# A change to a kernel

A Trainium2 kernel in raw Bass. Each change is traced through the code before it is run; then its result is given, and at the end why.

## The inputs

The reference program's inputs, by name, type and shape:

~~~text
L0_attn_x: float32 [4, 512, 128]
L0_attn_norm_w: float32 [128]
L0_attn_Wq: float32 [128, 128]
L0_attn_Wk: float32 [128, 128]
L0_attn_Wv: float32 [128, 128]
L0_attn_Wbeta: float32 [8, 128]
L0_attn_bbeta: float32 [8]
L0_attn_Wig: float32 [8, 128]
L0_attn_big: float32 [8]
L0_attn_Wog: float32 [8, 128]
L0_attn_bog: float32 [8]
L0_attn_Wout: float32 [128, 128]
L0_attn_bout: float32 [128]
L0_ffn_weight: float32 [128, 128]
L0_ffn_aux_weight1: float32 [128, 128]
L0_ffn_aux_weight2: float32 [128, 128]
L0_ffn_bias: float32 [128]
L1_attn_weight: float32 [2048, 128]
L1_ffn_router_w: float32 [128, 8]
L1_ffn_router_b: float32 [8]
L1_ffn_w1: float32 [8, 128, 512]
L1_ffn_b1: float32 [8, 512]
L1_ffn_w2: float32 [8, 512, 128]
L1_ffn_b2: float32 [8, 128]
L1_ffn_game_emb: float32 [8, 128]
L2_attn_w_qkv: float32 [128, 384]
L2_attn_wo: float32 [128, 128]
L2_attn_lambda_q1: float32 [8]
L2_attn_lambda_q2: float32 [8]
L2_attn_lambda_k1: float32 [8]
L2_attn_lambda_k2: float32 [8]
L2_attn_norm_w: float32 [16, 8]
L2_ffn_router_w: float32 [8, 128]
L2_ffn_w1: float32 [8, 128, 512]
L2_ffn_w2: float32 [8, 512, 128]
L3_attn_Wq: float32 [128, 128]
L3_attn_Wk: float32 [128, 128]
L3_attn_Wv: float32 [128, 128]
L3_attn_norm_w: float32 [8, 16]
L3_attn_Wo: float32 [128, 128]
L3_attn_bo: float32 [128]
L3_attn_diff_weight: float32 []
L3_ffn_gate_w: float32 [128, 8]
L3_ffn_w1: float32 [8, 128, 64]
L3_ffn_w2: float32 [8, 64, 128]
L3_ffn_w3: float32 [8, 128, 64]
~~~

## The kernel

This version passes the check below. Parts that the changes do not touch are left out, as marked.

~~~python
from contextlib import ExitStack
import numpy as np
import concourse.bass as bass
from concourse import mybir
F32 = mybir.dt.float32
I32 = mybir.dt.int32
U32 = mybir.dt.uint32
BF16 = mybir.dt.bfloat16
ALU = mybir.AluOpType
ACT = mybir.ActivationFunctionType
AX = mybir.AxisListType.X
P = 128
B, L, C = 4, 512, 128
# ... lines 14 to 18 left out
IT = HI // P
# ... lines 20 to 27 left out
        self.sem = ctx.enter_context(nc.semaphore(name))
        self.start = 0
    def at(self, n):
        return n + self.start
# ... lines 32 to 69 left out
def build(nc, a, out, upto=12, start=0):
    with ExitStack() as ctx:
# ... lines 72 to 79 left out
        k.routes = routed.get(start)
        k.load()
        for n in range(start, upto):
            k.gla_follows, k.last = n == 0, n == upto - 1
            k.routes = routed.get(n + 1) if n + 1 < upto else None
# ... lines 85 to 88 left out
class Kernel:
    def __init__(self, nc, ctx, a, out):
# ... lines 91 to 103 left out
        self.psum = ctx.enter_context(nc.psum_tensor("psum", [P, 8, 512], F32))
# ... lines 105 to 115 left out
        self.routes = None
# ... lines 117 to 133 left out
        names = "fresh stats moments variance root shift rows rows_act turned ready".split()
# ... lines 135 to 225 left out
        S = self.norm
# ... lines 227 to 232 left out
        S = self.norm
# ... lines 234 to 238 left out
        S = self.norm
# ... lines 240 to 261 left out
    def unread(self, pe, bank, n):
        for _ in range(n):
            pe.matmul(self.banks[bank].rearrange("p (m t) -> p m t", t=P), self.UPTOB[:],
                      self.identb[:].unsqueeze(1).broadcast_to([P, 4, P]), start=True, stop=True)
    def score_ahead(self, pe, done=None, batches=range(B)):
        if not self.routes:
            return
        S, banks = self.ahead, self.banks
        def scores(b):
            pe.wait_ge(S["columns"].sem, S["columns"].at(b + 1))
            for t in range(b * TB, (b + 1) * TB):
                last = pe.matmul(banks[2][:, t * E:(t + 1) * E], self.nT[:, t * P:(t + 1) * P],
                                 self.centred[:, self.routes - 1, :], start=True, stop=True)
# ... lines 275 to 287 left out
    def take_ahead(self, act, b):
        if not self.routes:
            return
        S = self.ahead
        act.wait_ge(S["turned"].sem, S["turned"].at(b + 1))
        act.activation(self.nT[:, b * L:(b + 1) * L], self.banks[b % 2], ACT.Copy).then_inc(S["columns"].sem, 1)
    def ahead_passed(self):
        if self.routes:
# ... lines 296 to 298 left out
        S, rs = self.norm, self.rs
# ... lines 300 to 305 left out
        S, rs = self.norm, self.rs
# ... lines 307 to 314 left out
        S = self.norm
# ... lines 316 to 319 left out
        S, rs = self.norm, self.rs
# ... lines 321 to 334 left out
        S, rs = self.norm, self.rs
# ... lines 336 to 340 left out
        S = self.norm
# ... lines 342 to 350 left out
        S = self.norm
# ... lines 352 to 356 left out
        S = self.norm
# ... lines 358 to 363 left out
        S = self.norm
# ... lines 365 to 369 left out
    def ffn0(self):
# ... lines 371 to 391 left out
        fresh = self.norm["fresh"]
        with nc.Block() as block:
# ... lines 394 to 401 left out
            def _(pe):
# ... lines 403 to 421 left out
                self.score_ahead(pe, fresh)
            @block.vector
            def _(dve):
# ... lines 425 to 435 left out
                for b in range(B):
                    dve.wait_ge(tanhed.sem, tanhed.at(b + 1))
                    s = slice(b * TB, (b + 1) * TB)
                    dve.scalar_tensor_tensor(out=X[:, s, :], in0=y[:, s, :], scalar=0.5, in1=X[:, s, :],
                                             op0=ALU.mult, op1=ALU.add).then_inc(fresh.sem, 1)
                    if b:
                        dve.wait_ge(fresh.sem, fresh.at(b))
                        self.moments(dve, b - 1)
                dve.wait_ge(fresh.sem, fresh.at(B))
# ... lines 445 to 460 left out
        fresh.passed(B)
# ... lines 462 to 476 left out
    def gla(self):
        nc, a, X, nT, banks, psum = self.nc, self.a, self.X, self.nT, self.banks, self.psum
# ... lines 479 to 519 left out
        M = sb("M", [P, B, C])
# ... lines 521 to 527 left out
        S = {n: self.semaphore_of(f"gla_{n}") for n in names + loop_names}
# ... lines 529 to 843 left out
    def moe(self, kind, half):
        nc, a, X, N, nT, rt, banks = self.nc, self.a, self.X, self.N, self.nT, self.rt, self.banks
        one, K = kind == 1, kind
        M = K * NT
        T, R = M, M + E - 1
# ... lines 849 to 852 left out
        IN_FLIGHT, OUT_FLIGHT = 6, 4
# ... lines 854 to 863 left out
        GT = sb("GT", [P, E, T])
# ... lines 865 to 870 left out
        PSUM = sb("PSUM", [P, M])
        PI = sb("PI", [P, 3, M], I32)
        PF = sb("PF", [P, 2, M])
        EQ = sb("EQ", [P, M, T], BF16)
        RHS = sb("RHS", [P, M, 2, T], BF16)
        OHS = sb("OHS", [P, M, P], BF16)
        LOW = sb("LOW", [P, T])
        SLOT = sb("SLOT", [P, 2, T])
        ROWS = sb("ROWS", [P, 2, T], I32)
# ... lines 880 to 892 left out
        XR = sb("XR", [P, T, P])
        XT = sb("XT", [P, XS, P])
        H = sb("H", [P, HS, IT * P])
        Y = sb("Y", [P, T, P])
# ... lines 897 to 919 left out
        fresh = self.norm["fresh"]
        names = ("chosen ranked placed spread inverted indexed experts tabled turned xt up gelu "
                 "down y copied stepped cleared chosen_t bias added mixed weighed constants").split()
        S = {n: self.semaphore_of(f"moe_{n}") for n in names}
# ... lines 924 to 927 left out
        scattered = [self.semaphore_of(f"moe_scattered{i}") for i in range(OUT_FLIGHT)]
        back = [self.semaphore_of(f"batch_in{b}") for b in range(B)]
        at = 0
        const = {}
        for name, n in (("over", T), ("tri", E * E), ("cols", P), ("tile", M), ("order", E), ("steps", R), ("row", 1)):
# ... lines 933 to 943 left out
        with nc.Block() as block:
            @block.sync
            def _(sp):
# ... lines 947 to 960 left out
                for i in range(OUT_FLIGHT):
                    sp.wait_ge(scattered[i].sem, scattered[i].at(16 * len(range(i, T, OUT_FLIGHT))))
                for b in range(B):
                    for k in range(K):
                        m = k * NT + b * TB
                        sp.dma_start(YB[k][:, b * TB:(b + 1) * TB, :],
                                     y_dram[m * P:(m + TB) * P].rearrange("(t p) c -> p t c", p=P)
                                     ).then_inc(back[b].sem, 16)
            @block.gpsimd
            def _(pool):
# ... lines 971 to 976 left out
                        pool.wait_ge(gathered[r % IN_FLIGHT].sem, gathered[r % IN_FLIGHT].at(16 * (r // IN_FLIGHT)))
                    pool.indirect_dma_start(XG[:, r % AHEAD, :], None, rows_dram,
                                            bass.IndirectOffsetOnAxis(ap=ROWS[:, 0, r:r + 1].bitcast(U32), axis=0)
                                            ).then_inc(gathered[r % IN_FLIGHT].sem, 16)
                def scatter(r):
                    pool.wait_ge(S["y"].sem, S["y"].at(r + E))
                    if r >= OUT_FLIGHT:
                        pool.wait_ge(scattered[r % OUT_FLIGHT].sem, scattered[r % OUT_FLIGHT].at(16 * (r // OUT_FLIGHT)))
                    pool.indirect_dma_start(y_dram, bass.IndirectOffsetOnAxis(ap=ROWS[:, 1, r:r + 1].bitcast(U32), axis=0),
                                            Y[:, r, :], None).then_inc(scattered[r % OUT_FLIGHT].sem, 16)
                if fix_now:
                    self.fill_fixed(pool, FIX)
                pool.memset(Y[:], 0.0).then_inc(S["cleared"].sem, 1)
                pool.wait_ge(S["cleared"].sem, S["cleared"].at(1))
                pool.wait_ge(stored.sem, stored.at(16 * B))
                pool.wait_ge(S["indexed"].sem, S["indexed"].at(1))
                for r in range(AHEAD):
                    gather(r)
                for r in range(T):
                    scatter(r)
                    if r + AHEAD < T:
                        gather(r + AHEAD)
            @block.tensor
            def _(pe):
                def turn(r):
                    pe.wait_ge(gathered[r % IN_FLIGHT].sem, gathered[r % IN_FLIGHT].at(16 * (r // IN_FLIGHT + 1)))
                    if r >= 2:
                        pe.wait_ge(S["xt"].sem, S["xt"].at(r - 1))
                    pe.transpose(turn_at(r), XG[:, r % AHEAD, :], self.ident[:]).then_inc(S["turned"].sem, 1)
                def up(r):
                    pe.wait_ge(S["stepped"].sem, S["stepped"].at(r + 1))
                    pe.wait_ge(S["copied"].sem, S["copied"].at(r + 1))
                    if r > UPS:
                        pe.wait_ge(S["gelu"].sem, S["gelu"].at(r - UPS))
                    for it in range(IT):
                        last = pe.matmul(up_banks[r % len(up_banks)][:, it * P:(it + 1) * P], W[:, r % DEEP, it * P:(it + 1) * P],
                                         XT[:, r % XS, :], start=True, stop=True)
                    last.then_inc(S["up"].sem, 1)
                def expert(r):
                    return pe.value_load(EIDI[0:1, r:r + 1], min_val=0, max_val=E - 1)
                def down(r, e):
                    if r == 0 and not_awaited:
                        pe.wait_ge(resident.sem, resident.at(16 * E))
                    pe.wait_ge(S["gelu"].sem, S["gelu"].at(r + 1))
                    if r >= 2:
                        pe.wait_ge(S["y"].sem, S["y"].at(r - 1))
                    for it in range(IT):
                        last = pe.matmul(down_at(r), H[:, r % HS, it * P:(it + 1) * P], DOWN[:, bass.ds(e, 1), it * P:(it + 1) * P].rearrange("p e n -> p (e n)"),
                                         start=(it == 0), stop=(it == IT - 1))
                    last.then_inc(S["down"].sem, 1)
                def bias(b):
                    if b == 0:
                        pe.wait_ge(S["chosen_t"].sem, S["chosen_t"].at(2))
                        pe.wait_ge(late.sem, late.at(16 * len(aux)))
                    if b:
                        pe.wait_ge(S["added"].sem, S["added"].at(b))
                    pe.matmul(banks[7], OHT[:], b2[:, b * L:(b + 1) * L], start=True, stop=True
                              ).then_inc(S["bias"].sem, 1)
                def unread(bank, n):
# ... lines 1036 to 1042 stand in the diff
                          ).then_inc(S["ranked"].sem, 1)
                if one:
                    pe.matmul(banks[7][:, 0:P], OH[:].rearrange("p e m -> p (e m)"), self.identb[:],
                              start=True, stop=True).then_inc(S["chosen_t"].sem, 1)
                pe.wait_ge(S["placed"].sem, S["placed"].at(1))
                for m in range(M):
                    pe.wait_ge(S["spread"].sem, S["spread"].at(m + 1))
# ... lines 1050 to 1055 stand in the diff
                turn(1)
                up(0)
                turn(2)
                turn(3)
                up(1)
                turn(4)
                for r in range(2, UPS):
                    up(r)
                for r in range(R):
                    if r + TURNS < T:
                        turn(r + TURNS)
                    if r + UPS < R:
                        up(r + UPS)
                    down(r, of)
                    if r + 1 < R:
# ... lines 1071 to 1083 stand in the diff
                best = rt[:, 2]
                self.norm_all_rows(act)
                if not one:
                    act.preload_act_table(ACT.Exp)
                    act.wait_ge(S["shifted"].sem, S["shifted"].at(1))
                    act.activation(rt[:, 1], rt[:, 0], ACT.Exp)
                    act.activation(best[:, :, 1], best[:, :, 0], ACT.Exp).then_inc(S["powered"].sem, 1)
                else:
                    act.wait_ge(S["chosen_t"].sem, S["chosen_t"].at(1))
                    act.activation(OHT[:], banks[7][:, 0:P], ACT.Copy).then_inc(S["chosen_t"].sem, 1)
                act.preload_act_table(ACT.Gelu)
                def copy_up(r):
                    e = act.value_load(EIDI[0:1, r:r + 1], min_val=0, max_val=E - 1)
                    if r >= DEEP:
                        act.wait_ge(S["up"].sem, S["up"].at(r - DEEP + 1))
                    act.activation(W[:, r % DEEP, :], UP[:, bass.ds(e, 1), :].rearrange("p e n -> p (e n)"), ACT.Copy
                                   ).then_inc(S["copied"].sem, 1)
                if not_awaited:
                    act.wait_ge(resident.sem, resident.at(16 * E))
                act.wait_ge(S["experts"].sem, S["experts"].at(1))
                for r in range(COPIED):
                    copy_up(r)
                for r in range(R):
                    act.wait_ge(S["up"].sem, S["up"].at(r + 1))
                    if r >= HS:
                        act.wait_ge(S["down"].sem, S["down"].at(r - HS + 1))
                    if one:
                        if r == 0:
                            act.wait_ge(S["tabled"].sem, S["tabled"].at(1))
                        for it in range(IT):
                            s = slice(it * P, (it + 1) * P)
                            last = act.activation(H[:, r % HS, s], up_banks[r % len(up_banks)][:, s], ACT.Gelu, bias=B1[:, r, it:it + 1])
                    else:
                        last = act.activation(H[:, r % HS, :], up_banks[r % len(up_banks)], ACT.Gelu)
                    last.then_inc(S["gelu"].sem, 1)
                    if r + COPIED < R:
                        copy_up(r + COPIED)
                act.preload_act_table(ACT.Sqrt)
                if not one:
                    for b in range(B):
                        act.wait_ge(back[b].sem, back[b].at(32))
                        if b == 0:
                            act.wait_ge(S["weighed"].sem, S["weighed"].at(1))
                        for t in range(b * TB, (b + 1) * TB):
                            last = act.activation(YB[1][:, t, :], YB[1][:, t, :], ACT.Copy, scale=CW[:, 1, t:t + 1])
                        last.then_inc(S["mixed"].sem, 1)
                        if b:
                            self.take_ahead(act, b - 1)
                    self.take_ahead(act, B - 1)
                else:
                    for b in range(B):
                        self.take_ahead(act, b)
            @block.vector
            def _(dve):
                ch = Chain(dve, S["step"])
                logits = rt[:, 4]
                v, e, best, tie = rt[:, 0], rt[:, 1], rt[:, 2], rt[:, 3]
                def over(col):
                    return col.unsqueeze(2).broadcast_to(s3)
# ... lines 1143 to 1185 left out
                ch.link(dve.tensor_tensor(EQ[:], PF[:, 0].unsqueeze(2).broadcast_to([P, M, T]),
                                          const["tile"].unsqueeze(1).broadcast_to([P, M, T]), ALU.is_equal))
                dve.tensor_tensor(RHS[:, :, 0, :], EQ[:], const["tile"].unsqueeze(2).broadcast_to([P, M, T]), ALU.mult)
# ... lines 1189 to 1194 left out
                ch.link(dve.tensor_copy(LOW[:], banks[2][:, T:2 * T]))
                ch.link(dve.scalar_tensor_tensor(out=d, in0=banks[2][:, 0:T], scalar=float(P), in1=LOW[:], op0=ALU.mult,
# ... lines 1197 to 1200 left out
                ch.link(dve.tensor_tensor(GT[:], FROM[:].unsqueeze(2).broadcast_to([P, E, T]),
                                          const["over"].unsqueeze(1).broadcast_to([P, E, T]), ALU.is_ge))
# ... lines 1203 to 1244 left out
                def tile(r):
                    return dve.value_load(TIDI[0:1, r:r + 1], min_val=0, max_val=T - 1)
# ... lines 1247 to 1249 left out
                def step(r):
                    t = tile(r)
                    dve.wait_ge(S["xt"].sem, S["xt"].at(min(r + 1, T)))
# ... lines 1253 to 1285 left out
                for r in range(R):
                    if r + TURNS < T:
# ... lines 1288 to 1295 left out
                for b in range(B):
                    t = slice(b * TB, (b + 1) * TB)
                    dve.wait_ge(back[b].sem, back[b].at(16 * K))
# ... lines 1299 to 1306 left out
                    ins.then_inc(fresh.sem, 1)
                    if b:
                        dve.wait_ge(fresh.sem, fresh.at(b))
                        self.moments(dve, b - 1)
                dve.wait_ge(fresh.sem, fresh.at(B))
# ... lines 1312 to 1320 left out
        for n in ("turned", "xt"):
            S[n].passed(T)
# ... lines 1323 to 1332 left out
        fresh.passed(B)
# ... lines 1334 to 1338 left out
        for i in range(IN_FLIGHT):
            gathered[i].passed(16 * len(range(i, T, IN_FLIGHT)))
        for i in range(OUT_FLIGHT):
            scattered[i].passed(16 * len(range(i, T, OUT_FLIGHT)))
        for b in range(B):
            back[b].passed(16 * K)
# ... lines 1345 to 1355 left out
    def ffn3(self):
# ... lines 1357 to 1373 left out
        S = {n: self.semaphore_of(f"f3_{n}") for n in "cols ct parts expand z tanh h".split()}
# ... lines 1375 to 1378 left out
        U = B * IT
        BANK_OF = (0, 1, 3, 2)
        counts = {}
        with nc.Block() as block:
# ... lines 1383 to 1397 left out
                if not kept:
                    self.fill_fixed(pool, FIX)
            @block.tensor
            def _(pe):
                def project(u):
                    b, it = divmod(u, IT)
                    if u >= 2:
                        pe.wait_ge(S["z"].sem, S["z"].at(u - 1))
                    for s in range(2):
                        last = pe.matmul(banks[4 + 2 * (u % 2) + s], self.f3w[:, s, it * P:(it + 1) * P],
                                         nT[:, b * L:(b + 1) * L], start=True, stop=True)
                    last.then_inc(S["proj"].sem, 1)
                def columns(b):
                    for j in range(TB):
                        last = pe.matmul(banks[BANK_OF[b]][0:3 * E, j * P:(j + 1) * P],
                                         PARTS[:, b * TB + j].rearrange("p k e -> p (k e)"), self.identb[:],
                                         start=True, stop=True)
                    last.then_inc(S["cols"].sem, 1)
                def expand(u):
                    b, it = divmod(u, IT)
                    if u < 2:
                        pe.wait_ge(S["ct"].sem, S["ct"].at(u + 1))
                    elif it == 0:
                        pe.wait_ge(S["ct"].sem, S["ct"].at(b + 1))
                    if u >= 2:
                        pe.wait_ge(S["spread"].sem, S["spread"].at(u - 1))
                    pe.matmul(banks[u % 2], SELB[:, it * P:(it + 1) * P], CT[:, b * L:(b + 1) * L],
                              start=True, stop=True).then_inc(S["expand"].sem, 1)
                def down(b, t):
                    out = banks[2 + (b + 1) % 2]
                    if t == 0:
                        pe.wait_ge(S["h"].sem, S["h"].at(IT * (b + 1)))
                        if b == 0:
                            pe.wait_ge(S["ct"].sem, S["ct"].at(B))
                        if b >= 2:
                            pe.wait_ge(S["x"].sem, S["x"].at(b - 1))
                    for it in range(IT):
                        last = pe.matmul(out[:, t * P:(t + 1) * P], hT[:, b % 2, it, t * P:(t + 1) * P],
                                         self.f3d[:, it, :], start=(it == 0), stop=(it == IT - 1))
                    last.then_inc(S["out"].sem, 1)
                if not kept:
                    pe.wait_ge(weights.sem, 48)
                    for s in range(2):
                        pe.matmul(banks[6 + s], self.CENTRE[:], self.f3w[:, s, :], start=True, stop=True
                                  ).then_inc(centre.sem, 1)
                    pe.wait_ge(centre.sem, centre.at(4))
                for u in range(2):
                    project(u)
                pe.wait_ge(S["parts"].sem, S["parts"].at(1))
                pe.wait_ge(S["constants"].sem, S["constants"].at(1))
                for b in range(B):
                    columns(b)
                for u in range(2):
                    expand(u)
                for u in range(U):
                    if u + 2 < U:
                        project(u + 2)
                        expand(u + 2)
                    if u >= IT:
# ... lines 1457 to 1462 stand in the diff
                act.preload_act_table(ACT.Exp)
                if not kept:
                    for s in range(2):
                        act.wait_ge(centre.sem, centre.at(2))
                        act.activation(self.f3w[:, s, :], banks[6 + s], ACT.Copy).then_inc(centre.sem, 1)
                act.wait_ge(S["shifted"].sem, S["shifted"].at(1))
                act.activation(rt[:, 1], rt[:, 0], ACT.Exp).then_inc(S["powered"].sem, 1)
                act.preload_act_table(ACT.Silu)
                def take(b):
                    act.wait_ge(S["cols"].sem, S["cols"].at(b + 1))
                    act.activation(CT[:, b * L:(b + 1) * L], banks[BANK_OF[b]][0:3 * E, :], ACT.Copy
                                   ).then_inc(S["ct"].sem, 1)
                def spread(u):
                    act.wait_ge(S["expand"].sem, S["expand"].at(u + 1))
                    if u >= 2:
                        act.wait_ge(S["z"].sem, S["z"].at(u - 1))
                    act.activation(CX[:, u % 2, :], banks[u % 2], ACT.Copy).then_inc(S["spread"].sem, 1)
                take(0)
                take(1)
                spread(0)
                take(2)
                take(3)
                spread(1)
                for u in range(U):
                    act.wait_ge(S["z"].sem, S["z"].at(u + 1))
                    if u >= 2:
                        act.wait_ge(S["h"].sem, S["h"].at(u - 1))
                    act.activation(th[:, u % 2, :], z[:, u % 2, 0, :], ACT.Silu, scale=1.0).then_inc(S["tanh"].sem, 1)
                    if u + 2 < U:
                        spread(u + 2)
                act.preload_act_table(ACT.Sqrt)
            @block.vector
            def _(dve):
                ch = Chain(dve, S["step"])
                s3 = [P, NT, E]
                v, e, best, tie, logits, second, chosen, rest = (rt[:, k] for k in range(8))
                def over(col):
                    return col.unsqueeze(2).broadcast_to(s3)
                def choose(into):
                    ch.link(dve.tensor_reduce(best[:, :, 1], tie, AX, ALU.max))
                    ch.link(dve.tensor_tensor(into, tie, over(best[:, :, 1]), ALU.is_equal))
                def preferred(values, at_most):
                    ch.link(dve.tensor_tensor(tie, values, over(at_most), ALU.is_equal))
                    ch.link(dve.tensor_tensor(tie, tie, self.prefer[:].unsqueeze(1).broadcast_to(s3), ALU.mult))
                def routed():
                    N_ = self.norm
                    dve.wait_ge(N_["root"].sem, N_["root"].at(1))
                    dve.reciprocal(rs[:, 2, :], rs[:, 1, :]).then_inc(N_["variance"].sem, 1)
                    dve.wait_ge(N_["variance"].sem, N_["variance"].at(1))
                    scored = self.ahead["scored"]
                    dve.wait_ge(scored.sem, scored.at(B))
                    ch.link(dve.tensor_tensor(logits, banks[2][:, 0:NT * E].rearrange("p (t e) -> p t e", e=E),
                                              over(rs[:, 2, :]), ALU.mult))
                    ch.link(dve.tensor_reduce(best[:, :, 0], logits, AX, ALU.max))
                    dve.tensor_tensor(v, logits, over(best[:, :, 0]), ALU.subtract).then_inc(S["shifted"].sem, 1)
                    preferred(logits, best[:, :, 0])
                    choose(chosen)
                    ch.link(dve.scalar_tensor_tensor(out=rest, in0=chosen, scalar=NEG, in1=logits, op0=ALU.mult,
                                                     op1=ALU.add))
# ... lines 1522 to 1561 left out
                for u in range(U):
                    if u + 1 < U:
# ... lines 1564 to 1583 left out
        for n in ("expand", "z", "tanh", "h", "spread", "proj"):
            S[n].passed(U)
# ... lines 1586 to 1594 left out
    def diff_attention(self, kind):
        nc, a, X, N, nT, psum, banks = self.nc, self.a, self.X, self.N, self.nT, self.psum, self.banks
# ... lines 1597 to 1653 left out
        S = {n: self.semaphore_of(f"at_{n}") for n in names}
# ... lines 1655 to 1660 left out
        fresh = self.norm["fresh"]
# ... lines 1662 to 1722 left out
        after = turn[("gather", groups - 1, 0)]
# ... lines 1724 to 1747 left out
        with nc.Block() as block:
# ... lines 1749 to 1791 left out
            def _(pe):
# ... lines 1793 to 1835 left out
                    for qt in range(TB):
                        last = pe.matmul(out[:, qt * P:(qt + 1) * P], NM[:, qt, s * P:(s + 1) * P],
                                         self.identb[:], start=False, stop=qt == TB - 1)
                    last.then_inc(S["placed"].sem, 1)
                def score(n, i):
                    kt, at = divmod(i, 4)
                    if i == 0:
                        pe.wait_ge(S["shifted"].sem, S["shifted"].at(stacks * (n + 1)))
                    bank_free(("score", n, i))
                    r, buf, g, m = where(n, MAPS[at])
                    pe.matmul(bank_of(("score", n, i)), KM[r, buf, g, m, kt * P:(kt + 1) * P],
                              QM[r, n % 2, MAPS[at] // slots, :], start=True, stop=True).then_inc(S["score"].sem, 1)
                def value(n, c):
                    pe.wait_ge(S["exp"].sem, at16("exp", n, 4 * c + 3))
                    if c == 0:
                        pe.wait_ge(S["vstage"].sem, S["vstage"].at(n + 1))
                        if n and n % GROUP == 0:
                            pe.wait_ge(S["taken"].sem, S["taken"].at(n // GROUP))
                    for j in range(4):
                        last = pe.matmul(banks[4][32 * j:32 * j + 32, :], VST[:, n % 2, c, j // 2, :],
                                         EX[:, n % 2, c, j, :], start=c == 0 and n % GROUP == 0,
                                         stop=c == TB - 1 and ended(n) is not None)
                    if c == TB - 1:
                        last.then_inc(S["value"].sem, 1)
                def gather(u):
                    pe.wait_ge(S["taken"].sem, S["taken"].at(u + 1))
                    bank_free(("gather", u, 0))
                    out = bank_of(("gather", u, 0))
                    for qt in range(TB):
                        last = pe.transpose(out[:, qt * P:(qt + 1) * P], OT[:, qt * P:(qt + 1) * P], self.ident[:])
                    last.then_inc(S["gathered"].sem, 1)
                def vectors(b):
                    self.norm_ready(pe, b)
                    for j in range(TB):
                        t = b * TB + j
                        last = pe.matmul(banks[b][:, j * P:(j + 1) * P], nT[:, t * P:(t + 1) * P], WV[:],
                                         start=True, stop=True)
                    last.then_inc(S["vproj"].sem, 1)
                def turn_rows(b):
                    if b == 0:
                        pe.wait_ge(S["reduced"].sem, S["reduced"].at(PK * items))
                    pe.wait_ge(S["post"].sem, S["post"].at(6 * b + 4))
                    out = banks[b if b + 1 < B else 4]
                    for j in range(TB):
                        last = pe.transpose(out[:, j * P:(j + 1) * P], ON[:, b * TB + j, :], self.ident[:])
                    last.then_inc(turned.sem, 1)
                def project_out(b):
                    if kind == 2:
                        if b == 0:
                            pe.wait_ge(S["reduced"].sem, S["reduced"].at(PK * items))
                        pe.wait_ge(ready.sem, ready.at(b + 1))
                    else:
                        if b == 0:
                            pe.wait_ge(S["weighed"].sem, S["weighed"].at(1))
                        pe.wait_ge(copied.sem, copied.at(b + 1))
                    if b + 1 == B:
                        pe.wait_ge(fresh.sem, fresh.at(1))
                    for j in range(TB):
# ... lines 1894 to 1899 stand in the diff
                self.norm_ready(pe, 0)
                for s in range(2):
                    project(0, s, banks[6 + s])
                pe.wait_ge(aload.sem, aload.at(16 * (len(aux) - 1)))
                for b in range(B):
                    vectors(b)
                    if b + 2 < B:
                        self.norm_turn(pe, b + 2)
                pe.wait_ge(S["vready"].sem, S["vready"].at(B))
                pe.wait_ge(filled.sem, filled.at(2))
                for p in range(LEAD - PEAKS):
                    peak(*divmod(p, PK))
                pe.wait_ge(S["qk_rest"].sem, S["qk_rest"].at(2))
                for s in range(stacks):
                    place(0, s)
                for p in range(LEAD - PEAKS, LEAD):
                    peak(*divmod(p, PK))
                for n in range(items):
                    for i in range(16):
                        for p in range(PK * n + LEAD, min(PK * (n + 1) + LEAD, PK * items)):
                            if AHEAD_OF[p - PK * n - LEAD] == i:
                                peak(*divmod(p, PK))
                        score(n, i)
                        if i in AT_PLACE and n + 1 < items:
                            place(n + 1, AT_PLACE.index(i))
                        if i == AT_GATHER and ended(n - 2) is not None:
                            gather(ended(n - 2))
                        if i in AT_PROJECT and split_at(n) is not None:
                            u = ("project", split_at(n), AT_PROJECT.index(i))
                            bank_free(u)
                            project(u[1], u[2], bank_of(u))
                        values_at = AT_VALUE if n + 1 < items else AT_VALUE_LAST
                        if i in values_at and n:
                            value(n - 1, values_at.index(i))
                        if n + 1 == items and i in AT_VALUE_OWN:
                            value(n, AT_VALUE_OWN.index(i))
                        if kind == 3 and n == items - 1 and i in AT_TURN:
                            turn_rows(AT_TURN.index(i))
                if kind == 3:
                    project_out(0)
                    project_out(1)
                value(items - 1, TB - 1)
                if kind == 3:
                    gather(ended(items - 2))
                    project_out(2)
                    gather(ended(items - 1))
                else:
                    gather(ended(items - 1))
# ... lines 1948 to 1953 stand in the diff
                    self.unread(pe, 5, 3)
                    project_out(B - 1)
                    self.unread(pe, 5, 6)
                    self.score_ahead(pe, fresh, range(B - 1, B))
                else:
                    self.unread(pe, 4, 4)
                    pe.wait_ge(S["post"].sem, S["post"].at(6 * B - 3))
                    self.unread(pe, 4, 6)
                    pe.wait_ge(S["post"].sem, S["post"].at(6 * B - 1))
                    self.unread(pe, 4, 3)
                    pe.wait_ge(S["post"].sem, S["post"].at(6 * B))
                    self.unread(pe, 4, 5)
                    self.score_ahead(pe, fresh, range(1))
                    project_out(B - 1)
                    self.score_ahead(pe, fresh, range(1, B))
            @block.scalar
            def _(act):
                def high(b, s, src):
                    act.wait_ge(S["qk_proj"].sem, S["qk_proj"].at(2 * b + s + 1))
                    if b:
                        act.wait_ge(written[s].sem, written[s].at(16 * len(copies[s]) * b))
                    act.activation(PART[:, s, 0, :], src, ACT.Copy).then_inc(S["qk_high"].sem, 1)
                def mid(b, s):
                    act.wait_ge(S["qk_rest"].sem, S["qk_rest"].at(2 * b + s + 1))
                    act.activation(PART[:, s, 1, :], REST[:, s, :], ACT.Copy).then_inc(S["qk_mid"].sem, 1)
                def exp(n, i):
                    kt, j = divmod(i, 4)
                    if i == 0 and n >= 2:
                        act.wait_ge(S["value"].sem, S["value"].at(n - 1))
                    act.wait_ge(S["score"].sem, at16("score", n, i))
                    act.activation(EX[:, n % 2, kt, MAPS[j], :], bank_of(("score", n, i)), ACT.Exp,
                                   scale=SM_SCALE).then_inc(S["exp"].sem, 1)
                def shift(n, s):
                    act.wait_ge(S["placed"].sem, S["placed"].at(stacks * n + s + 1))
                    if n >= 2:
                        act.wait_ge(S["score"].sem, at16("score", n - 2, 15))
                    act.activation(QM[:, n % 2, s, :], bank_of(("place", n, s)), ACT.Copy
                                   ).then_inc(S["shifted"].sem, 1)
                def take(u):
                    act.wait_ge(S["value"].sem, S["value"].at(GROUP * (u + 1)))
                    if u:
                        act.wait_ge(S["gathered"].sem, S["gathered"].at(u))
                    act.activation(OT[:], banks[4], ACT.Copy).then_inc(S["taken"].sem, 1)
                def copy_rows(b):
                    act.wait_ge(turned.sem, turned.at(b + 1))
                    act.wait_ge(S["vstage"].sem, S["vstage"].at(per_b * (b + 1)))
                    act.activation(ONT[:, b * L:(b + 1) * L], banks[b if b + 1 < B else 4], ACT.Copy
                                   ).then_inc(copied.sem, 1)
                def root_of(part):
                    act.wait_ge(root_in.sem, root_in.at(part + 1))
                    act.activation(RM[:, 1, sums_of(part)], RM[:, 2, sums_of(part)], ACT.Sqrt).then_inc(root.sem, 1)
                self.norm_root(act)
                for b in range(1, B):
                    self.norm_last_row(act, b)
                self.norm_take(act, 0)
                self.norm_take(act, 1)
                act.preload_act_table(ACT.Exp)
                for s in range(2):
                    high(0, s, banks[6 + s])
# ... lines 2013 to 2071 left out
            def _(dve):
# ... lines 2073 to 2140 left out
                def settle(b):
# ... lines 2142 to 2149 left out
                    ins.then_inc(fresh.sem, 1)
                def seen(b):
                    dve.wait_ge(fresh.sem, fresh.at(b + 1))
# ... lines 2153 to 2350 left out
        fresh.passed(B)
        stage.close()
    def attention1(self):
        nc, a, X, N, nT, psum, banks = self.nc, self.a, self.X, self.N, self.nT, self.psum, self.banks
# ... lines 2355 to 2375 left out
        S = {n: self.semaphore_of(f"at_{n}") for n in names}
# ... lines 2377 to 2404 left out
        with nc.Block() as block:
# ... lines 2406 to 2430 left out
                                        sp.dma_start(stack[rows_of(j), 0, piece, :], pieces_of(s, 0, j, piece)
                                                     ).then_inc(signal.sem, 16)
                            continue
                        for j in range(slots):
                            sp.dma_start(QS[rows_of(j), b % 2, 4 * h:4 * h + 4, :], stack_of(0, b, j, h)
                                         ).then_inc(stacked[b % 2 * 2 + h].sem, 16)
                            if b or h:
                                sp.dma_start(KS[rows_of(j), b % 2, 4 * h:4 * h + 4, :], stack_of(1, b, j, h)
                                             ).then_inc(stacked[b % 2 * 2 + h].sem, 16)
            @block.tensor
            def _(pe):
                def bank_free(u):
                    r = turn[u]
                    if r < 4:
                        return
                    user = ring[r - 4]
                    if user[0] == "score":
                        pe.wait_ge(S["exp"].sem, at8("exp", user[1], user[2]))
                    else:
                        pe.wait_ge(S["qk_rest"].sem, S["qk_rest"].at(user[1] + 1))
                def project(b, out):
                    pe.matmul(out, ORDER[:, 0, :], nT[:, b * L:(b + 1) * L], start=True, stop=True
                              ).then_inc(S["qk_proj"].sem, 1)
                def score(n, i):
                    kt, j = divmod(i, slots)
                    b, g = divmod(n, per_b)
                    if i == 0 and n == 0:
                        pe.wait_ge(S["first_copied"].sem, S["first_copied"].at(1))
                    if i == 0 and n == 1:
                        pe.wait_ge(quarter.sem, quarter.at(16 * 2 * slots))
                    if i == 0 and n == 2:
                        pe.wait_ge(stacked[0].sem, stacked[0].at(16 * 2 * slots))
                    if i == 0 and n and g % 4 == 0:
                        half = stacked[b % 2 * 2 + g // 4]
                        pe.wait_ge(half.sem, half.at(16 * 2 * slots * (b // 2 + 1)))
                    bank_free(("score", n, i))
                    r = rows_of(j)
                    keys, q = KS[r, b % 2, g, kt * P:(kt + 1) * P], QS[r, b % 2, g, :]
                    if n == 0:
                        r = slice(32 * j, 32 * j + 32)
                        keys, q = FIRST[r, kt * P:(kt + 1) * P], FIRST[r, :]
                    pe.matmul(bank_of(("score", n, i)), keys, q,
                              start=True, stop=True).then_inc(S["score"].sem, 1)
                def value(n, j):
                    if n:
                        pe.wait_ge(S["taken"].sem, at2("taken", n - 1, j))
                    pe.wait_ge(S["exp"].sem, at8("exp", n, 7))
                    for kt in range(TB):
                        last = pe.matmul(banks[4 + j], N[:, n // per_b * TB + kt, :], EX[:, n % 2, kt, j, :],
                                         start=kt == 0, stop=kt == TB - 1)
                    last.then_inc(S["value"].sem, 1)
                def gather(n, j):
                    if n == 0 and j == 0:
                        pe.wait_ge(aload.sem, aload.at(16))
                    pe.wait_ge(S["taken"].sem, at2("taken", n, j))
                    if n:
                        pe.wait_ge(S["joined"].sem, at2("joined", n - 1, j))
                    for qt in range(TB):
# ... lines 2489 to 2494 stand in the diff
                self.norm_ready(pe, 0)
                project(0, banks[4])
                pe.matmul(banks[5], ORDER[:, 1, :], nT[:, 0:L], start=True, stop=True).then_inc(S["first_proj"].sem, 1)
                for b in range(2, B):
                    self.norm_turn(pe, b)
                self.norm_ready(pe, B - 1)
                for i in range(8):
                    score(0, i)
                for n in range(items):
                    for j in range(slots):
                        if n == 0 and j == 0:
                            value(n, j)
                        for i in range(4 * j, 4 * j + 4):
                            if n + 1 < items:
                                score(n + 1, i)
                        u = ("project", (n + 1) // per_b + 1, 0)
                        if j == 0 and u in turn and (n + 1) % per_b == AT_SPLIT:
                            bank_free(u)
                            project(u[1], bank_of(u))
                        if n or j:
                            value(n, j)
                        if j == 0 and n:
                            gather(n - 1, 1)
                        if j == 1:
                            gather(n, 0)
                gather(items - 1, 1)
                pe.wait_ge(S["exp"].sem, at8("exp", items - 1, 7))
                self.score_ahead(pe)
            @block.scalar
            def _(act):
                def high(b, src):
                    act.wait_ge(S["qk_proj"].sem, S["qk_proj"].at(b + 1))
                    if b:
                        for s in range(2):
                            act.wait_ge(written[s].sem, written[s].at(16 * len(copies[s]) * b))
                    act.activation(PART[:, 0, :], src, ACT.Copy).then_inc(S["qk_high"].sem, 1)
                def mid(b):
                    act.wait_ge(S["qk_rest"].sem, S["qk_rest"].at(b + 1))
                    act.activation(PART[:, 1, :], REST[:], ACT.Copy).then_inc(S["qk_mid"].sem, 1)
                def exp(n, i):
                    kt, j = divmod(i, slots)
                    if i == 0 and n >= 2:
                        act.wait_ge(S["value"].sem, at2("value", n - 2, 1))
                        act.wait_ge(S["inverted"].sem, S["inverted"].at(n - 1))
                    act.wait_ge(S["score"].sem, at8("score", n, i))
                    act.activation(EX[:, n % 2, kt, j, :], bank_of(("score", n, i)), ACT.Exp, scale=SM_SCALE,
                                   accum_out=SUMS[:, n % 2, j, kt:kt + 1]).then_inc(S["exp"].sem, 1)
                self.norm_root(act)
                for b in range(1, B):
                    self.norm_last_row(act, b)
                self.norm_take(act, 0)
                high(0, banks[4])
                self.norm_take(act, 1)
                mid(0)
                act.wait_ge(S["first_proj"].sem, S["first_proj"].at(1))
                act.activation(FIRST, banks[5], ACT.Copy).then_inc(S["first_copied"].sem, 1)
                for b in range(2, B):
                    self.norm_take(act, b)
# ... lines 2553 to 2657 left out
def layout(i):
# ... lines 2659 to 2661 left out
    a["f0w"] = np.stack([i["L0_ffn_weight"].T, i["L0_ffn_aux_weight1"], i["L0_ffn_aux_weight2"]], axis=1)
    a["f0bias"] = everywhere(i["L0_ffn_bias"])
    a["router1"] = i["L1_ffn_router_w"]
    a["router2"] = i["L2_ffn_router_w"].T
# ... lines 2666 to 2671 left out
    a["game"] = i["L1_ffn_game_emb"].T
# ... lines 2673 to 2684 left out
    a["wqk3"] = np.stack([spread(i["L3_attn_Wq"].T, 2, 8), spread(i["L3_attn_Wk"].T, 2, 8)], axis=1)
    a["wv2"], a["wv3"] = qkv[:, 2 * C:], i["L3_attn_Wv"].T
    a["wo2"], a["wo3"] = i["L2_attn_wo"], i["L3_attn_Wo"].T
# ... lines 2688 to 2691 left out
    a["gla_w"] = np.concatenate([i[f"L0_attn_{n}"] for n in ("Wq", "Wk", "Wv", "Wbeta", "Wig", "Wog")]).T
    a["gla_nw"] = i["L0_attn_norm_w"].reshape(C, 1)
    a["gla_gb"] = everywhere(np.concatenate([i[f"L0_attn_{n}"] for n in ("bbeta", "big", "bog")]))
    a["gla_wo"], a["gla_bo"] = i["L0_attn_Wout"].T, everywhere(i["L0_attn_bout"])
# ... lines 2696 to 2707 left out
~~~

## The check

Each version is built for the chip and then run in the instruction-level simulator with its race detector on. The run must end, and the outputs must be finite and agree with the reference within bounds. A version can fail by a data race, a semaphore race, a deadlock, NaN or inf, wrong values, a read of memory that it has not written, or a refusal by the build. The simulator fills memory that was never written with NaN and refuses most reads of bytes that still belong to an earlier tile.

## Change 1, to the kernel above

~~~diff
--- before.py
+++ after.py
@@ -1036,7 +1036,9 @@
                     for _ in range(n):
                         pe.matmul(banks[bank], self.identb[:], OHS[:, 0:4, :].rearrange("p m t -> p (m t)"),
                                   start=True, stop=True)
+                self.unread(pe, 6, 12)
                 pe.wait_ge(S["chosen"].sem, S["chosen"].at(1))
+                self.unread(pe, 6, 4)
                 pe.matmul(banks[1][:, M * E:(M + 1) * E], ONESB[:], UPCOUNT[:, :, M - 1], start=True, stop=True)
                 pe.matmul(banks[1][:, 0:M * E], ONESB[:], UPCOUNT[:].rearrange("p e m -> p (e m)"), start=True, stop=False)
                 pe.matmul(banks[1][:, 0:M * E], UPTOB[:], OH[:].rearrange("p e m -> p (e m)"), start=False, stop=True
@@ -1050,6 +1052,7 @@
                     last = pe.matmul(banks[2][:, 0:2 * T], OHS[:, m, :], RHS[:, m].rearrange("p a r -> p (a r)"),
                                      start=(m == 0), stop=(m == M - 1))
                 last.then_inc(S["inverted"].sem, 1)
+                self.unread(pe, 6, 8)
                 pe.wait_ge(S["experts"].sem, S["experts"].at(1))
                 of = expert(0)
                 turn(0)
@@ -1071,13 +1074,16 @@
                         of = expert(r + 1)
                     if one and r in (2, 4, 6, 8):
                         bias((2, 4, 6, 8).index(r))
-                if self.routes:
-                    unread(3, 12)
-                    for i in range(OUT_FLIGHT):
-                        pe.wait_ge(scattered[i].sem, scattered[i].at(16 * len(range(i, T, OUT_FLIGHT))))
-                    unread(3, 10)
-                    pe.wait_ge(back[0].sem, back[0].at(16 * K))
-                    unread(3, 6)
+                unread(3, 12)
+                for i in range(OUT_FLIGHT):
+                    pe.wait_ge(scattered[i].sem, scattered[i].at(16 * len(range(i, T, OUT_FLIGHT))))
+                unread(3, 10)
+                pe.wait_ge(back[0].sem, back[0].at(16 * K))
+                unread(3, 6)
+                if not self.routes:
+                    for b in range(B):
+                        pe.wait_ge(fresh.sem, fresh.at(b + 1))
+                        unread(3, 8)
                 self.score_ahead(pe, fresh)
             @block.scalar
             def _(act):
@@ -1457,6 +1463,11 @@
                         down(u // IT - 1, u % IT)
                 for t in range(TB):
                     down(B - 1, t)
+                if not self.last:
+                    pe.wait_ge(S["z"].sem, S["z"].at(U))
+                    self.unread(pe, 5, 10)
+                    pe.wait_ge(S["x"].sem, S["x"].at(B))
+                    self.unread(pe, 5, 4)
             @block.scalar
             def _(act):
                 self.norm_root(act)
@@ -1894,6 +1905,7 @@
                         last = pe.matmul(OUT[b][:, j * P:(j + 1) * P], ONT[:, b * L + j * P:b * L + (j + 1) * P],
                                          WO[:], start=True, stop=True)
                     last.then_inc(proj.sem, 1)
+                self.unread(pe, 5, 6)
                 self.norm_turn(pe, 0)
                 self.norm_turn(pe, 1)
                 pe.wait_ge(first.sem, first.at(16))
@@ -1948,6 +1960,7 @@
                     for b in range(B - 1):
                         project_out(b)
                 if kind == 3:
+                    self.unread(pe, 4, 9)
                     pe.wait_ge(fresh.sem, fresh.at(B - 1))
                     self.score_ahead(pe, fresh, range(B - 1))
                     turn_rows(B - 1)
@@ -2489,6 +2502,7 @@
                         last = pe.matmul(banks[6 + j][:, qt * P:(qt + 1) * P], OT[:, j, qt * P:(qt + 1) * P],
                                          WL[:, n % per_b * slots + j, :], start=True, stop=True)
                     last.then_inc(S["gathered"].sem, 1)
+                self.unread(pe, 5, 6)
                 self.norm_turn(pe, 0)
                 self.norm_turn(pe, 1)
                 pe.wait_ge(first.sem, first.at(16))
~~~

### Trace

1. The diff, hunk by hunk.
 - H1, `moe`: `self.unread(pe, 6, 12)` before the `chosen` wait and `self.unread(pe, 6, 4)` after it. Bank 6, operands `self.UPTOB`, `self.identb`.
 - H2, `moe`: `self.unread(pe, 6, 8)` between the `inverted` increment and the `experts` wait.
 - H3, `moe`: the tail of `unread(3, …)` and waits on `scattered` and `back[0]` now run without `self.routes`. When not `self.routes`, four waits on `fresh` follow, each with `unread(3, 8)`.
 - H4, `ffn3`: if not `self.last`, waits on `z` at U and `x` at B, with writes to bank 5.
 - H5, `diff_attention`: six writes to bank 5 before `norm_turn`.
 - H6, kind 3: nine writes to bank 4 before the `fresh` wait.
 - H7, `attention1`: six writes to bank 5 before `norm_turn`.

2. Legality of the new matmul. `banks[bank].rearrange("p (m t) -> p m t", t=P)` is [128, 4, 128], 512 fp32 columns, exactly one 2 KiB bank. The moving operand is `identb` broadcast to [P, 4, P], also 512. The stationary operand is `UPTOB`, 128 columns. `start=True, stop=True` makes each a closed group. The Trainium skill's PSUM page limits one output to one bank, and that holds. The `start` clear reaches only that bank, so no open group in another bank loses its bits.

3. H1, bank 6. Could another engine still read bank 6? Everything PE issues in this block before `turn(0)` is printed: banks 1, 2 and, for kind 1, 7. No product of this block is in bank 6 at that point. Readers from the previous stage sit in an earlier `nc.Block()`. The early DVE work reads scores from bank 2. Bank 6 therefore has no printed reader here.

4. H1, operands. The twelve matmuls stand before `pe.wait_ge(S["chosen"].sem, …)`. Does that wait protect a write of `UPTOB`? The printed pool code of `moe` does `fill_fixed(pool, FIX)` and `memset(Y[:], 0.0)`. The former takes `FIX` and stands equally in `ffn3` under `not kept`, which suggests data for the following attention rather than this constant. `UPTOB` and `identb` are attributes of the kernel, used by a method callable from any stage. The line that fills `UPTOB` is left out, so this place stays a residual risk and not a finding. No printed write of it lies in `moe`.

5. H2. After the last `inverted` matmul on bank 2, eight writes go to bank 6. Next on PE come `experts`, `expert(0)`, `turn(0)`, `turn(1)`, `up(0)`. If `up_banks`, `turn_at` or `down_at` includes bank 6, its real product is written later by PE. The PSUM page states that matmuls start and complete in program order, so the dummy cannot overwrite it. DVE meanwhile reads `banks[2]` for `LOW` and `d`, another bank. This closes.

6. H3, bank 3. Could the last `down` outputs or gelu inputs lie in bank 3 when `unread(3, 12)` starts? For r = R-1, `down` waits `gelu` at R, so every up bank has been read. `y` is waited only to R-2, so one or two down slots may still be under DVE's read. `down_at` is left out. The same line already ran there for stages with `routes`. Does the newly admitted stage place its banks differently? The printed branching depends on `one` and `K`, and the names `half` and `routes` appear in none of the printed bank choices. Each kind seems to run with two halves, and the routed half already covers its layout. The inference is strong, though the definition itself is not printed.

7. H3, `OHS`. The local `unread` reads `OHS[:, 0:4, :]`, 512 bf16 columns. It was read by the `spread` loop for all m, which waited `spread` to M. No printed line rewrites it later. M = K*NT is 16 or 32, so four entries exist.

8. H3, waits. `scattered[i].at(16 * len(range(i, T, OUT_FLIGHT)))` is the final value of the slot, and SP waits for it too. `back[0].at(16 * K)` is 16 or 32, from K DMAs of 16 each; intermediate sums cannot reach it early, matching the DMA page's rule that only the full count means landed. No cycle appears: every `down` has been issued by then, `y` follows, pool scatters, and SP loads `YB`.

9. H3, `fresh`. DVE increments it once per b with `ins.then_inc(fresh.sem, 1)`, for values 1, 2, 3, 4; PE waits 1 (b = 0), 2, 3 and 4 (b = 3). DVE itself waits `fresh.at(B)`, and `fresh.passed(B)` confirms four. Do these increments need PE? They need `back[b]`, for kind 1 `added`, whose `bias` matmuls PE has issued by then, and, for kind 2, `mixed` from ACT. With no `routes`, `take_ahead` returns at once, so ACT does not wait on `turned`. There is no hang. `score_ahead` also returns. The waits only read a rising semaphore.

10. H4. U = B*IT. `project(u)` uses banks 4 + 2*(u % 2) + s, so bank 5 is u even, s = 1. The wait `z` at U covers the evacuation of every projection; `passed(U)` confirms that total. `down` writes banks 2 and 3, `expand` banks 0 and 1. Ten writes to bank 5 then meet no reader. The wait on `x` at B: `down(b, 0)` for b = 2 and 3 waits at 1 and 2, so there is one increment per batch. A total of B is the natural count; the line that increments it is left out. A shorter count would hang, but nothing printed suggests it.

11. H5 and H7. At the start of these blocks, PE writes bank 5, then turns. In `attention1` bank 5 is next written by PE with `first_proj`, and ACT copies `FIRST` after that semaphore; PE program order puts the dummy earlier. In `diff_attention` the first projections use 6 and 7. `norm_turn` comes later on PE. Both close.

12. H6, the riskiest bank. Bank 4 accumulates `value` with `start=c == 0 and n % GROUP == 0`. ACT empties it in `take(u)`, which increments `taken`. Just before the dummy stands `gather(ended(items - 1))`, whose first line waits `taken` at u + 1 for the last u. So the last copy of `banks[4]` has completed. Could `OUT[2]` be bank 4, still read by DVE? `project_out(2)` stands before that last `taken` wait, so such a choice would already overwrite the live sum. `turn_rows(B - 1)` writes bank 4 afterwards on PE, and `copy_rows(3)` reads after `turned`. This closes.

13. Weighing. No printed line yields a failure. The riskiest new access is bank 4 in H6, closed by `pe.wait_ge(S["taken"].sem, S["taken"].at(u + 1))`. What remains is the unprinted fill of `UPTOB`, `down_at`, and the increment of `x`. The forecast is a pass.

Verdict before the run: it passes the check (chance of passing: 85 in 100).

### Result

The version passed the check.

## Why change 1 passed

A near version failed with a data race:

~~~text
PsumBankConflict: PSUM bank conflict (core 0): PE WRITE(psum) and the earlier DVE READ(psum) both use PSUM bank 5, partitions 0-31, and nothing orders them: the earlier instruction is DVE instruction #2639 and engine PE is only synchronized with DVE instructions through #2625.
Prior Instruction I-29919 : DVE TensorCopy wait:S[at_gathered]>=95 out=[dt.float32@OS_3_set+1224:[[2176, 128], [272, 4], [1, 68]]] in=[dt.float32@psum_set+2560:[[4096, 128], [32, 16], [1, 17]]]  update:S[at_kept]++1
[cut]
~~~

From that version to this one:

~~~diff
--- before.py
+++ after.py
@@ -1961,5 +1961,5 @@
                         project_out(b)
                 if kind == 3:
-                    self.unread(pe, 5, 9)
+                    self.unread(pe, 4, 9)
                     pe.wait_ge(fresh.sem, fresh.at(B - 1))
                     self.score_ahead(pe, fresh, range(B - 1))
~~~

The place that could most easily break is the kind 3 tail, `self.unread(pe, 4, 9)`. It writes bank 4 just after `gather(ended(items - 1))`. Bank 4 held the attention sums that ACT copies in `take(u)`, through `act.activation(OT[:], banks[4], ACT.Copy).then_inc(S["taken"].sem, 1)`. The first line of `gather` is `pe.wait_ge(S["taken"].sem, S["taken"].at(u + 1))`, so PE already knows of that copy when the nine writes start. The next product in bank 4, from `turn_rows(B - 1)`, is a later PE write.

The near version differs in one argument, `self.unread(pe, 5, 9)`. Its message names a DVE TensorCopy reading psum offset 2560, which is 5 × 512, so bank 5. That copy waits on `at_gathered` and updates `at_kept`: it takes a gather's output out of PSUM. The message does not say which gather; the output offset 1224 = 4 × 272 + 2 × 68 points to the third of four 68-column slots, so it may be the gather before the last. PE was synchronized with DVE through #2625, while the read is #2639. No wait that PE passes before the added writes reaches that read, and none stands between the last gather and those writes; `fresh` comes after them.

The deciding rule is in the message and the Trainium skill's PSUM page: two engines must not use one bank and quadrant unordered. Moving the writes to bank 4 replaces the missing wait on DVE by the `taken` wait on ACT.

The trace in hindsight. The forecast was right. Step 12 decided it: it picked bank 4 in H6 and closed it with the `taken` wait inside the last `gather`. It did not note that bank 5 was still held by a gather's DVE reader; the near version's message shows that.



Some steps rested on left-out lines: 3 (DVE readers of bank 6), 4 (the fill of `UPTOB`), 6 (`down_at`, and "Each kind seems to run with two halves"), 10 (the increments of `x`) and 11 (the banks of `norm_turn`). For the simulated run the pass settles what hung on them: `UPTOB` was readable, `x` reached the awaited count, and no bank conflict was reported in bank 3, 5 or 6. It does not show how many halves each kind runs with. It settles none of them for a chip.

To carry over. When filler matmuls are added on PE, list the last reader of the chosen bank on each other engine and find the wait on PE's own queue that covers it. A wait that frees one bank, as `taken` does for bank 4, says nothing about the bank the following transposes wrote.
